# Rescheduling of the attention kernel's start-up and main loop: split f/g projection work across ScalarE and VectorE, per-piece semaphores, moved PSUM scratch, a triple-buffered probability tile and a later attend stage

A Trainium2 kernel in raw Bass, reviewed for correctness before it was run.

## The reference

~~~python
import numpy as np
import jax
import jax.numpy as jnp
def _softmax(x, axis=-1):
    return jax.nn.softmax(x, axis=axis)
def _gelu(x):
    return jax.nn.gelu(x, approximate=True)
def _silu(x):
    return jax.nn.silu(x)
def _sigmoid(x):
    return jax.nn.sigmoid(x)
def _layernorm(x, axis=-1, eps=1e-05):
    m = jnp.mean(x, axis=axis, keepdims=True)
    v = jnp.var(x, axis=axis, keepdims=True)
    return (x - m) / jnp.sqrt(v + eps)
def _scatter_add(tgt, idx, src, axis=0):
    return tgt.at[idx].add(src)
def _segment_sum(src, seg, n):
    return jax.ops.segment_sum(src, seg, n)
kernel_name = 'mk_conv_seq_d1_conv_nhwc256_r4_55cb96'
def setup_inputs(seed: int=0):
    np.random.seed(seed)
    _w = jnp.asarray
    def _rec_inputs():
        import jax
        import jax.numpy as jnp
        _gk = jax.random.key(seed)
        x = 7.22e-05 + 1 * jax.random.normal(jax.random.fold_in(_gk, 1), (8, 16, 16, 64), jnp.float32)
        return x
    x = _rec_inputs()
    def _L0_conv_setup():
        import jax, jax.numpy as jnp
        import numpy as np
        def _l2n(v, eps=1e-12):
            return v / (jnp.linalg.norm(v) + eps)
        def _sn(W, u):
            v = _l2n(W.T @ u)
            u_new = _l2n(W @ v)
            v = jax.lax.stop_gradient(v)
            u_new = jax.lax.stop_gradient(u_new)
            sigma = u_new @ (W @ v)
            return W / sigma
        def _conv1x1(x, W, b, u):
            return jnp.einsum('bhwc,cd->bhwd', x, _sn(W, u)) + b
        key = jax.random.key(seed)
        ks = jax.random.split(key, 14)
        B, H, W, C = (8, 16, 16, 64)
        Cq = C // 8
        s = lambda fan_in: 1.0 / np.sqrt(fan_in)
        return {'x': jax.random.normal(ks[0], (B, H, W, C), jnp.float32), 'Wf': jax.random.normal(ks[1], (C, Cq), jnp.float32) * s(C), 'bf': jnp.zeros((Cq,), jnp.float32), 'uf': jax.random.normal(ks[2], (C,), jnp.float32), 'Wg': jax.random.normal(ks[3], (C, Cq), jnp.float32) * s(C), 'bg': jnp.zeros((Cq,), jnp.float32), 'ug': jax.random.normal(ks[4], (C,), jnp.float32), 'Wh': jax.random.normal(ks[5], (C, C), jnp.float32) * s(C), 'bh': jnp.zeros((C,), jnp.float32), 'uh': jax.random.normal(ks[6], (C,), jnp.float32), 'Wc': jax.random.normal(ks[7], (C, C), jnp.float32) * s(C), 'bc': jnp.zeros((C,), jnp.float32), 'uc': jax.random.normal(ks[8], (C,), jnp.float32), 'gamma': jnp.float32(0.7)}
    _L0_conv_all = _L0_conv_setup()
    _L0_conv_in = {k: v for k, v in _L0_conv_all.items() if k in ('Wf', 'bf', 'uf', 'Wg', 'bg', 'ug', 'Wh', 'bh', 'uh', 'Wc', 'bc', 'uc', 'gamma')}
    del _L0_conv_all
    return {'x': x, 'L0_conv_Wf': _L0_conv_in['Wf'], 'L0_conv_bf': _L0_conv_in['bf'], 'L0_conv_uf': _L0_conv_in['uf'], 'L0_conv_Wg': _L0_conv_in['Wg'], 'L0_conv_bg': _L0_conv_in['bg'], 'L0_conv_ug': _L0_conv_in['ug'], 'L0_conv_Wh': _L0_conv_in['Wh'], 'L0_conv_bh': _L0_conv_in['bh'], 'L0_conv_uh': _L0_conv_in['uh'], 'L0_conv_Wc': _L0_conv_in['Wc'], 'L0_conv_bc': _L0_conv_in['bc'], 'L0_conv_uc': _L0_conv_in['uc'], 'L0_conv_gamma': _L0_conv_in['gamma']}
def reference(x, L0_conv_Wf, L0_conv_bf, L0_conv_uf, L0_conv_Wg, L0_conv_bg, L0_conv_ug, L0_conv_Wh, L0_conv_bh, L0_conv_uh, L0_conv_Wc, L0_conv_bc, L0_conv_uc, L0_conv_gamma):
    import jax
    import jax.numpy as jnp
    def _L0_conv_ref(x, Wf, bf, uf, Wg, bg, ug, Wh, bh, uh, Wc, bc, uc, gamma):
        import jax, jax.numpy as jnp
        import numpy as np
        def _l2n(v, eps=1e-12):
            return v / (jnp.linalg.norm(v) + eps)
        def _sn(W, u):
            v = _l2n(W.T @ u)
            u_new = _l2n(W @ v)
            v = jax.lax.stop_gradient(v)
            u_new = jax.lax.stop_gradient(u_new)
            sigma = u_new @ (W @ v)
            return W / sigma
        def _conv1x1(x, W, b, u):
            return jnp.einsum('bhwc,cd->bhwd', x, _sn(W, u)) + b
        B, H, W, C = x.shape
        N = H * W
        flat = lambda t: t.reshape(B, N, t.shape[-1])
        f = flat(_conv1x1(x, Wf, bf, uf))
        g = flat(_conv1x1(x, Wg, bg, ug))
        h = flat(_conv1x1(x, Wh, bh, uh))
        s = jnp.einsum('bqd,bkd->bqk', g, f)
        beta = jax.nn.softmax(s, axis=-1)
        o = jnp.einsum('bqk,bkc->bqc', beta, h)
        o = o.reshape(B, H, W, C)
        o = _conv1x1(o, Wc, bc, uc)
        return gamma * o + x
    def _gn(v, G=32, eps=1e-05):
        B_, H_, W_, C_ = v.shape
        g = v.reshape(B_, H_, W_, G, C_ // G)
        m = jnp.mean(g, axis=(1, 2, 4), keepdims=True)
        s = jnp.var(g, axis=(1, 2, 4), keepdims=True)
        return ((g - m) / jnp.sqrt(s + eps)).reshape(v.shape)
    def _ln_c(v, eps=1e-06):
        m = jnp.mean(v, axis=-1, keepdims=True)
        s = jnp.var(v, axis=-1, keepdims=True)
        return (v - m) / jnp.sqrt(s + eps)
    def _ln_t(v, eps=1e-05):
        m = jnp.mean(v, axis=-1, keepdims=True)
        s = jnp.var(v, axis=-1, keepdims=True)
        return (v - m) / jnp.sqrt(s + eps)
    def _to_tokens(v):
        B_, H_, W_, C_ = v.shape
        return v.reshape(B_, H_ * W_, C_)
    def _from_tokens(t, like):
        return t.reshape(like.shape)
    x = _L0_conv_ref(x, L0_conv_Wf, L0_conv_bf, L0_conv_uf, L0_conv_Wg, L0_conv_bg, L0_conv_ug, L0_conv_Wh, L0_conv_bh, L0_conv_uh, L0_conv_Wc, L0_conv_bc, L0_conv_uc, L0_conv_gamma)
    return x
_drawn_inputs = setup_inputs
def setup_inputs(seed=0):
    import zlib
    import numpy as np
    out = dict(_drawn_inputs(seed))
    spreads = {'L0_conv_bf': (0.0, 0.8),
     'L0_conv_bg': (0.0, 0.369),
     'L0_conv_bh': (0.0, 0.1),
     'L0_conv_bc': (0.0, 0.1)}
    factors = {'L0_conv_uh': 3.383, 'L0_conv_uc': 3.322}
    for name, (base, spread) in spreads.items():
        noise = np.random.default_rng([zlib.crc32(name.encode()), seed]).standard_normal(out[name].shape)
        drawn = base * np.exp(spread * noise) if base else spread * noise
        out[name] = jnp.asarray(drawn.astype(out[name].dtype))
    for name, factor in factors.items():
        out[name] = (out[name] * factor).astype(out[name].dtype)
    return out
~~~

## The kernel before

This version passed the check below.

~~~python
from contextlib import ExitStack
import numpy as np
import concourse.bass as bass
from concourse import mybir
P = 128
B, N, C, D = 8, 256, 64, 8
CHUNKS = 2
SETS = B // CHUNKS
PAIRS = SETS // 2
J = N // P
ROWS = P // SETS
BLOCKS = ROWS // D
V1 = C + 1
EPS = 1e-12
F32 = mybir.dt.float32
F32R = mybir.dt.float32r
ALU = mybir.AluOpType
ACT = mybir.ActivationFunctionType
AX_X = mybir.AxisListType.X
COLS = {}
_at = 0
for _name, _n in (("w_fg", D), ("w_hc", C), ("u_fg", 1), ("u_hc", 1), ("norm_rhs", 8), ("half", 2), ("b_h", 1),
                  ("w_g", 2 * ROWS), ("w_f", 2 * ROWS), ("bias_g", 1), ("bias_f", 1), ("neg_level_g", 1),
                  ("neg_level_f", 1), ("gamma", 1), ("w_hT", P), ("b_c", C)):
    COLS[_name] = (_at, _at + _n)
    _at += _n
NCONST = _at
NORM_CONST = COLS["w_g"][0]
def attention(nc, xt, x, consts, out):
    x_tok = x.rearrange("(s c) (p j) f -> c p s (j f)", c=CHUNKS, j=J)
    out_tok = out.rearrange("(s c) (p j) f -> c p s (j f)", c=CHUNKS, j=J)
    with ExitStack() as ctx:
        def sb(name, shape, dt=F32):
            return ctx.enter_context(nc.sbuf_tensor(name, shape, dt))
        def bank(name):
            return ctx.enter_context(nc.psum_tensor(name, [P, 512], F32))
        def sem(name):
            return ctx.enter_context(nc.semaphore(name))
        cst = sb("cst", [P, NCONST])
        x_t = sb("x_t", [P, CHUNKS, PAIRS, N])
        x_sb = sb("x_sb", [P, CHUNKS, SETS, J, C])
        y = sb("y", [P, 2])
        junk = sb("junk", [P, D + C])
        twice_norm = sb("twice_norm", [P, 2, 4])
        root = sb("root", [P, 8])
        recip_root = sb("recip_root", [P, 8])
        newton = sb("newton", [P, 8])
        r_y = sb("r_y", [P, 2, 2])
        r_w = sb("r_w", [P, 2, 2])
        r_w1 = sb("r_w1", [P, 2, 2])
        inv_sigma = sb("inv_sigma", [P, 2, 2])
        v_scale = sb("v_scale", [P, 1])
        bias_row = sb("bias_row", [P, C])
        bias_out = sb("bias_out", [P, C])
        w_v = sb("w_v", [P, 2, C])
        gf = sb("gf", [P, CHUNKS, 2, N])
        gf_hi = sb("gf_hi", [P, CHUNKS, 2, N], F32R)
        g_op = sb("g_op", [P, CHUNKS, N], F32R)
        f_lv = sb("f_lv", [P, CHUNKS, N], F32R)
        f_op = sb("f_op", [P, SETS, CHUNKS, N], F32R)
        ident = sb("ident", [P, P])
        neg_ones = sb("neg_ones", [P, P], F32R)
        v_sb = sb("v_sb", [P, CHUNKS, PAIRS, J, 2, V1])
        row_max = sb("row_max", [P, B, J])
        max_diag = sb("max_diag", [P, 2, J, P], F32R)
        p_t = sb("p_t", [P, 2, J, N])
        r_sum = sb("r_sum", [P, B, J])
        o_sb = sb("o_sb", [P, B, J, C])
        warm = sb("warm", [P, 2], mybir.dt.bfloat16)
        table_out = sb("table_out", [P, 1])
        ps_norm = bank("ps_norm")
        ps_gf = [bank("ps_gf0"), bank("ps_gf1")]
        ps_s = [bank("ps_s0"), bank("ps_s1")]
        ps_st = [bank("ps_st0"), bank("ps_st1")]
        ps_v = bank("ps_v")
        def const(name, lo=0, hi=P):
            a, b = COLS[name]
            return cst[lo:hi, a:b]
        norm_consts_in = sem("norm_consts_in")
        consts_in = sem("consts_in")
        xt_in = [sem("xt_in0"), sem("xt_in1")]
        x_in = [sem("x_in0"), sem("x_in1")]
        warm_set = sem("warm_set")
        zeros_set = sem("zeros_set")
        ident_zero = sem("ident_zero")
        ident_set = sem("ident_set")
        ones_set = sem("ones_set")
        t_ready = sem("t_ready")
        y_ready = sem("y_ready")
        norm_rhs_ready = sem("norm_rhs_ready")
        norms_ready = sem("norms_ready")
        roots_ready = sem("roots_ready")
        sigma_step = sem("sigma_step")
        sigma_ready = sem("sigma_ready")
        v_scale_ready = sem("v_scale_ready")
        bias_step = sem("bias_step")
        bias_ready = sem("bias_ready")
        x_bias_ready = sem("x_bias_ready")
        wv_ready = sem("wv_ready")
        wv_copied = sem("wv_copied")
        gf_ready = sem("gf_ready")
        gf_copied = sem("gf_copied")
        hi_ready = sem("hi_ready")
        g_ready = sem("g_ready")
        f_level_ready = sem("f_level_ready")
        f_ready = sem("f_ready")
        v_ready = sem("v_ready")
        v_copied = sem("v_copied")
        scores_ready = sem("scores_ready")
        max_ready = sem("max_ready")
        diag_ready = sem("diag_ready")
        scores_t_ready = sem("scores_t_ready")
        probs_ready = sem("probs_ready")
        out_ready = sem("out_ready")
        recip_ready = sem("recip_ready")
        scaled = sem("scaled")
        summed = sem("summed")
        last_done = sem("last_done")
        stored = sem("stored")
        block = ctx.enter_context(nc.Block())
        def values(ps):
            return ps[:, :].rearrange("p (a j e f) -> p a j e f", a=PAIRS, j=J, e=2)
        norm_rhs = const("norm_rhs").rearrange("p (n a) -> p n a", n=2)
        squares = ps_norm[:, 256:264]
        def outputs(k):
            return ps_gf[k % 2][:, 0:2 * J * V1].rearrange("p (b j f) -> p b j f", b=2, j=J)
        def output(i, j):
            if i == B - 1:
                return [ps_norm, ps_v][j][:, 0:V1]
            return outputs(i // 2)[:, i % 2, j]
        @block.sync
        def _(sp):
            sp.dma_start(cst[:, 0:NORM_CONST], consts[:, 0:NORM_CONST]).then_inc(norm_consts_in, 16)
            sp.dma_start(cst[:, NORM_CONST:], consts[:, NORM_CONST:]).then_inc(consts_in, 16)
            sp.dma_start(x_t[:, 1], xt[:, 1]).then_inc(xt_in[1], 16)
            for c in range(CHUNKS):
                sp.dma_start(x_sb[:, c].rearrange("p s j f -> p s (j f)"), x_tok[c]).then_inc(x_in[c], 16)
            for k in range(B // 2 - 1):
                c, s = divmod(2 * k, SETS)
                sp.wait_ge(summed, k + 1)
                sp.dma_start(out_tok[c][:, s:s + 2],
                             o_sb[:, 2 * k:2 * k + 2].rearrange("p b j f -> p b (j f)")).then_inc(stored, 16)
            for i in (B - 2, B - 1):
                sp.wait_ge(last_done, J * (i - (B - 2)) + J)
                sp.dma_start(out_tok[i // SETS][:, i % SETS],
                             o_sb[:, i].rearrange("p j f -> p (j f)")).then_inc(stored, 16)
            sp.wait_ge(stored, 16 * (B // 2 + 1))
        @block.gpsimd
        def _(pool):
            pool.memset(ident[:, :], 0.0).then_inc(ident_zero, 1)
            pool.wait_ge(ident_zero, 1)
            pool.affine_select(out=ident[:, :], in_=ident[:, :], compare_op=ALU.not_equal, fill=1.0, base=0,
                               pattern=[[-1, P]], channel_multiplier=1).then_inc(ident_set, 1)
            pool.memset(v_sb[:, :, :, :, :, C:V1], 1.0).then_inc(ones_set, 1)
            pool.wait_ge(bias_ready, 1)
            for c in range(CHUNKS):
                pool.wait_ge(x_in[c], 16)
                xs = x_sb[:, c].rearrange("p s j f -> p (s j) f")
                pool.tensor_tensor(xs, xs, bias_out[:, :].unsqueeze(1).to_broadcast([P, SETS * J, C]),
                                   ALU.add).then_inc(x_bias_ready, 1)
            for k in range(B // 2 - 1):
                c, s = divmod(2 * k, SETS)
                pool.wait_ge(scaled, k + 1)
                pool.wait_ge(x_bias_ready, c + 1)
                pool.tensor_tensor(o_sb[:, 2 * k:2 * k + 2], o_sb[:, 2 * k:2 * k + 2], x_sb[:, c, s:s + 2],
                                   ALU.add).then_inc(summed, 1)
        @block.scalar
        def _(act):
            act.dma_start(x_t[:, 0], xt[:, 0]).then_inc(xt_in[0], 16)
            act.wait_ge(warm_set, 1)
            act.activation(table_out[:, :], warm[:, 0:1], ACT.Sqrt)
            act.wait_ge(wv_ready, 1)
            act.wait_ge(zeros_set, 1)
            for e in range(2):
                act.activation(w_v[C * e:C * e + C, e, :], ps_v[C * e:C * e + C, 0:C], ACT.Copy).then_inc(wv_copied, 1)
            act.wait_ge(norms_ready, 1)
            act.activation(root[:, :], squares, ACT.Sqrt).then_inc(roots_ready, 1)
            act.wait_ge(sigma_ready, 1)
            act.wait_ge(consts_in, 16)
            def project(c):
                act.wait_ge(gf_ready, c + 1)
                for n, (name, w) in enumerate((("bias_g", 1), ("bias_f", 0))):
                    act.activation(gf[:, c, n], ps_gf[c][:, N * n:N * n + N], ACT.Identity, bias=const(name),
                                   scale=inv_sigma[:, 0, w:w + 1]).then_inc(gf_copied, 1)
            def copy_values(c):
                act.wait_ge(v_ready, c + 1)
                act.wait_ge(v_scale_ready, 1)
                act.activation(v_sb[:, c, :, :, :, 0:C], values([ps_v, ps_norm][c]), ACT.Copy,
                               scale=v_scale[:, 0:1]).then_inc(v_copied, 1)
            project(0)
            project(1)
            for i in range(B):
                act.wait_ge(scores_t_ready, i + 1)
                if i >= 2:
                    act.wait_ge(out_ready, J * (i - 1))
                act.activation(p_t[:, i % 2].rearrange("p j n -> p (j n)"), ps_st[i % 2][:, :],
                               ACT.Exp).then_inc(probs_ready, 1)
                if i in (0, 1):
                    copy_values(i)
        @block.vector
        def _(dve):
            dve.memset(warm[:, :], 0.0).then_inc(warm_set, 1)
            dve.memset(w_v[:, :, :], 0.0).then_inc(zeros_set, 1)
            dve.memset(neg_ones[:, :].bitcast(F32), -1.0).then_inc(zeros_set, 1)
            dve.memset(f_op[:, :, :, :].bitcast(F32), 0.0).then_inc(zeros_set, 1)
            dve.wait_ge(t_ready, 1)
            dve.wait_ge(norm_consts_in, 16)
            for n, (name, lo, w) in enumerate((("w_fg", 0, D), ("w_hc", D, C))):
                dve.tensor_tensor_reduce(junk[:, lo:lo + w], ps_norm[:, lo:lo + w], const(name), 1.0, 0.0, ALU.mult,
                                         ALU.add, y[:, n:n + 1]).then_inc(y_ready, 1)
            dve.wait_ge(y_ready, 2)
            dve.tensor_tensor(norm_rhs[:, :, 0:2], const("half").unsqueeze(1).to_broadcast([P, 2, 2]),
                              y[:, :].unsqueeze(2).to_broadcast([P, 2, 2]), ALU.mult).then_inc(norm_rhs_ready, 1)
            dve.wait_ge(roots_ready, 1)
            dve.reciprocal(recip_root[:, :], root[:, :]).then_inc(sigma_step, 1)
            dve.wait_ge(sigma_step, 1)
            dve.tensor_tensor(newton[:, :], squares, recip_root[:, :], ALU.mult).then_inc(sigma_step, 1)
            dve.wait_ge(sigma_step, 2)
            dve.tensor_tensor(twice_norm[:, :, :].rearrange("p n a -> p (n a)"), newton[:, :], root[:, :],
                              ALU.add).then_inc(sigma_step, 1)
            dve.wait_ge(sigma_step, 3)
            dve.reciprocal(r_y[:, :, :], twice_norm[:, :, 0:2]).then_inc(sigma_step, 1)
            dve.wait_ge(sigma_step, 4)
            dve.scalar_tensor_tensor(out=r_w[:, :, :], in0=twice_norm[:, :, 2:4], scalar=2 * EPS, in1=r_y[:, :, :],
                                     op0=ALU.add, op1=ALU.mult).then_inc(sigma_step, 1)
            dve.wait_ge(sigma_step, 5)
            dve.tensor_scalar(r_w1[:, :, :], r_w[:, :, :], EPS, 1.0, ALU.mult, ALU.add).then_inc(sigma_step, 1)
            dve.wait_ge(sigma_step, 6)
            dve.tensor_tensor(inv_sigma[:, :, :], r_w1[:, :, :], r_w[:, :, :], ALU.mult).then_inc(sigma_ready, 1)
            dve.wait_ge(sigma_ready, 1)
            dve.tensor_scalar(v_scale[:, :], inv_sigma[:, 1, 0:1], inv_sigma[:, 1, 1:2], const("gamma"), ALU.mult,
                              ALU.mult).then_inc(v_scale_ready, 1)
            dve.scalar_tensor_tensor(out=bias_row[:, :], in0=ps_norm[:, 128:128 + C], scalar=inv_sigma[:, 1, 1:2],
                                     in1=const("b_c"), op0=ALU.mult, op1=ALU.add).then_inc(bias_step, 1)
            dve.wait_ge(bias_step, 1)
            dve.tensor_scalar(bias_out[:, :], bias_row[:, :], const("gamma"), None, ALU.mult).then_inc(bias_ready, 1)
            def split(c):
                dve.wait_ge(gf_copied, 2 * c + 2)
                dve.tensor_copy(gf_hi[:, c], gf[:, c]).then_inc(hi_ready, 1)
                dve.wait_ge(hi_ready, c + 1)
                dve.scalar_tensor_tensor(out=f_lv[:, c], in0=gf_hi[:, c, 1].bitcast(F32), scalar=const("neg_level_f"),
                                         in1=gf[:, c, 1], op0=ALU.mult, op1=ALU.add).then_inc(f_level_ready, 1)
                dve.scalar_tensor_tensor(out=g_op[:, c], in0=gf_hi[:, c, 0].bitcast(F32), scalar=const("neg_level_g"),
                                         in1=gf[:, c, 0], op0=ALU.mult, op1=ALU.add).then_inc(g_ready, 1)
                dve.wait_ge(f_level_ready, c + 1)
                for s in range(SETS):
                    rows = slice(ROWS * s, ROWS * s + ROWS)
                    dve.tensor_copy(f_op[rows, s, c], f_lv[rows, c]).then_inc(f_ready, 1)
            def maxima(i):
                dve.wait_ge(scores_ready, i + 1)
                dve.tensor_reduce(row_max[:, i], ps_s[i % 2][:, :].rearrange("p (j n) -> p j n", j=J), AX_X,
                                  ALU.max).then_inc(max_ready, 1)
            def diagonal(i):
                dve.wait_ge(max_ready, i + 1)
                if i >= 2:
                    dve.wait_ge(scores_t_ready, i - 1)
                dve.tensor_tensor(max_diag[:, i % 2], ident[:, :].unsqueeze(1).to_broadcast([P, J, P]),
                                  row_max[:, i].unsqueeze(2).to_broadcast([P, J, P]), ALU.mult).then_inc(diag_ready, 1)
            def finish(k):
                dve.wait_ge(out_ready, J * (2 * k + 2))
                dve.reciprocal(r_sum[:, 2 * k:2 * k + 2], outputs(k)[:, :, :, C]).then_inc(recip_ready, 1)
                dve.wait_ge(recip_ready, k + 1)
                dve.tensor_tensor(o_sb[:, 2 * k:2 * k + 2], outputs(k)[:, :, :, 0:C],
                                  r_sum[:, 2 * k:2 * k + 2].unsqueeze(3).to_broadcast([P, 2, J, C]),
                                  ALU.mult).then_inc(scaled, 1)
            split(0)
            dve.wait_ge(ident_set, 1)
            maxima(0)
            for i in range(B):
                if i + 1 < B:
                    maxima(i + 1)
                diagonal(i)
                if i == 0:
                    split(1)
                if i % 2 == 1 and i >= 3:
                    finish(i // 2 - 1)
            dve.wait_ge(x_bias_ready, CHUNKS)
            for i in (B - 2, B - 1):
                for j in range(J):
                    dve.wait_ge(out_ready, J * i + (J if i < B - 1 else j + 1))
                    dve.reciprocal(r_sum[:, i, j:j + 1], output(i, j)[:, C:V1]).then_inc(recip_ready, 1)
                    dve.wait_ge(recip_ready, B // 2 - 1 + J * (i - (B - 2)) + j + 1)
                    dve.scalar_tensor_tensor(out=o_sb[:, i, j], in0=output(i, j)[:, 0:C],
                                             scalar=r_sum[:, i, j:j + 1], in1=x_sb[:, i // SETS, i % SETS, j],
                                             op0=ALU.mult, op1=ALU.add).then_inc(last_done, 1)
        @block.tensor
        def _(pe):
            mm = nc.tensor.matmul
            pe.wait_ge(warm_set, 1)
            for _ in range(WARM):
                mm(ps_s[0][:, 0:256], warm[:, 0:1].to_broadcast([P, P]), warm[:, 0:1].to_broadcast([P, 256]),
                   start=True, stop=True)
            pe.wait_ge(norm_consts_in, 16)
            for lo in (0, C):
                rows = (lo, lo + C)
                for u, w, col, n in (("u_fg", "w_fg", 0, D), ("u_hc", "w_hc", D, C)):
                    mm(ps_norm[lo:lo + C, col:col + n], const(u, *rows).to_broadcast([C, C]), const(w, *rows),
                       start=True, stop=True)
            mm(ps_norm[:, 128:128 + C], const("b_h", C, P).to_broadcast([C, P]), const("w_hc", C, P),
               start=True, stop=True).then_inc(t_ready, 1)
            def project(c):
                pe.wait_ge(xt_in[c], 16)
                for n, w in enumerate(("w_g", "w_f")):
                    for a in range(PAIRS):
                        last = mm(ps_gf[c][2 * ROWS * a:2 * ROWS * (a + 1), N * n:N * n + N], const(w), x_t[:, c, a],
                                  start=True, stop=True)
                last.then_inc(gf_ready, 1)
            def values_of(c):
                if c == 0:
                    pe.wait_ge(wv_copied, 2)
                else:
                    pe.wait_ge(bias_step, 1)
                ps = values([ps_v, ps_norm][c])
                for a in range(PAIRS):
                    for j in range(J):
                        last = mm(ps[:, a, j].rearrange("p e f -> p (e f)"), x_t[:, c, a, P * j:P * j + P],
                                  w_v[:, :, :].rearrange("p e f -> p (e f)"), start=True, stop=True)
                last.then_inc(v_ready, 1)
            def scores(i):
                c, s = divmod(i, SETS)
                pe.wait_ge(g_ready, c + 1)
                pe.wait_ge(f_ready, i + 1)
                if i >= 2:
                    pe.wait_ge(max_ready, i - 1)
                for j in range(J):
                    last = mm(ps_s[i % 2][:, N * j:N * j + N], g_op[:, c, P * j:P * j + P], f_op[:, s, c],
                              start=True, stop=True)
                last.then_inc(scores_ready, 1)
            def scores_t(i):
                c, s = divmod(i, SETS)
                if i >= 2:
                    pe.wait_ge(probs_ready, i - 1)
                ps = ps_st[i % 2][:, :].rearrange("p (k n) -> p k n", k=J)
                for k in range(J):
                    mm(ps[:, k], f_op[:, s, c, P * k:P * k + P], g_op[:, c], start=(k == 0), stop=False,
                       skip_group_check=True)
                pe.wait_ge(diag_ready, i + 1)
                for j in range(J):
                    last = mm(ps[:, :, P * j:P * j + P], neg_ones[:, :],
                              max_diag[:, i % 2, j].unsqueeze(1).to_broadcast([P, J, P]), start=False,
                              stop=(j == J - 1), skip_group_check=True)
                last.then_inc(scores_t_ready, 1)
            def attend(i):
                c, s = divmod(i, SETS)
                a, e = divmod(s, 2)
                pe.wait_ge(probs_ready, i + 1)
                pe.wait_ge(v_copied, c + 1)
                if i % 2 == 0:
                    if i >= 4:
                        pe.wait_ge(scaled, i // 2 - 1)
                    else:
                        pe.wait_ge(gf_copied, i + 2)
                if i == 0:
                    pe.wait_ge(ones_set, 1)
                for j in range(J):
                    for k in range(J):
                        last = mm(output(i, j), p_t[:, i % 2, k, P * j:P * j + P],
                                  v_sb[:, c, a, k, e], start=(k == 0), stop=(k == J - 1))
                    last.then_inc(out_ready, 1)
            pe.wait_ge(consts_in, 16)
            mm(ps_v[:, 0:C], const("w_hT", C, P), const("w_hc", C, P), start=True, stop=True).then_inc(wv_ready, 1)
            project(0)
            pe.wait_ge(norm_rhs_ready, 1)
            for n in range(2):
                last = mm(squares[:, 4 * n:4 * n + 4], y[:, n:n + 1].to_broadcast([P, P]), norm_rhs[:, n],
                          start=True, stop=True)
            last.then_inc(norms_ready, 1)
            project(1)
            values_of(0)
            pe.wait_ge(zeros_set, 3)
            scores(0)
            scores(1)
            values_of(1)
            for i in range(B):
                scores_t(i)
                if i + 2 < B:
                    scores(i + 2)
                if i >= 1:
                    attend(i - 1)
            attend(B - 1)
WARM = 15
def pack_constants(Wf, bf, uf, Wg, bg, ug, Wh, bh, uh, Wc, bc, uc, gamma):
    z = np.zeros((P, NCONST), np.float32)
    def col(name):
        return z[:, COLS[name][0]:COLS[name][1]]
    col("w_fg")[:C], col("w_fg")[C:] = Wf, Wg
    col("w_hc")[:C], col("w_hc")[C:] = Wh, Wc
    col("u_fg")[:, 0] = np.concatenate([uf, ug])
    col("u_hc")[:, 0] = np.concatenate([uh, uc])
    for n, u in enumerate((uf, ug, uh, uc)):
        col("norm_rhs")[C * (n % 2):C * (n % 2) + C, 4 * (n // 2) + 2 + n % 2] = u
    col("half")[:C, 0] = 1.0
    col("half")[C:, 1] = 1.0
    col("bias_g")[:, 0] = np.tile(bg, P // D)
    col("bias_f")[:, 0] = np.tile(bf, P // D)
    part = np.arange(P) // D % BLOCKS
    col("neg_level_g")[:, 0] = np.where(part // 2 == 1, -1.0, 0.0)
    col("neg_level_f")[:, 0] = np.where(part % 2 == 1, -1.0, 0.0)
    col("gamma")[:] = gamma
    col("b_h")[C:, 0] = bh
    for e in range(2):
        rows, cols = slice(C * e, C * e + C), slice(ROWS * e, ROWS * e + ROWS)
        col("w_g")[rows, cols] = np.tile(Wg, (1, BLOCKS))
        col("w_f")[rows, cols] = np.tile(Wf, (1, BLOCKS))
        col("w_hT")[C:, C * e:C * e + C] = Wh.T
    col("b_c")[:] = bc
    return z
def kernel(**inputs):
    import numpy as _np
    import concourse.bacc as _bacc
    from concourse.bass_utils import run_bass_kernel_spmd as _run
    a = {k.replace("L0_conv_", ""): _np.asarray(v) for k, v in inputs.items()}
    x = a.pop("x")
    shape = x.shape
    xt = x.reshape(PAIRS, 2, CHUNKS, P, J, C).transpose(1, 5, 2, 0, 4, 3).reshape(P, CHUNKS, PAIRS, N)
    arrays = {"in_xt": _np.ascontiguousarray(xt), "in_x": _np.ascontiguousarray(x.reshape(B, N, C)),
              "in_consts": pack_constants(**a)}
    nc = _bacc.Bacc("TRN2", target_bir_lowering=False, num_devices=1)
    args = [nc.dram_tensor(k, v.shape, F32, kind="ExternalInput").ap() for k, v in arrays.items()]
    out = nc.dram_tensor("out", (B, N, C), F32, kind="ExternalOutput").ap()
    attention(nc, *args, out)
    r = _run(nc, [arrays], core_ids=[0])
    return r.results[0]["out"].reshape(shape)
~~~

## The change

The change shortens the path to the first scores and keeps TensorE busy in the loop. Chunk 0's f projection goes to the `ps_st[0]` bank, so VectorE evacuates it while ScalarE evacuates g, and placing f into `f_op` is shared between the two engines under one semaphore per (chunk, set). The bias product moves to `ps_s[1]`, the norm matmuls go ahead of the projections, and the exp table is loaded early. In the loop, the max subtraction is separated from the transposed scores and `attend` runs two trips behind, with `p_t` widened to three slots.

~~~diff
--- before.py
+++ after.py
@@ -62,13 +62,13 @@
         neg_ones = sb("neg_ones", [P, P], F32R)
         v_sb = sb("v_sb", [P, CHUNKS, PAIRS, J, 2, V1])
         row_max = sb("row_max", [P, B, J])
         max_diag = sb("max_diag", [P, 2, J, P], F32R)
-        p_t = sb("p_t", [P, 2, J, N])
+        p_t = sb("p_t", [P, 3, J, N])
         r_sum = sb("r_sum", [P, B, J])
         o_sb = sb("o_sb", [P, B, J, C])
-        warm = sb("warm", [P, 2], mybir.dt.bfloat16)
-        table_out = sb("table_out", [P, 1])
+        one = nc.const_aps.tensor(1.0, [P, 1], mybir.dt.bfloat16)
+        table_out = sb("table_out", [P, 2])
         ps_norm = bank("ps_norm")
         ps_gf = [bank("ps_gf0"), bank("ps_gf1")]
         ps_s = [bank("ps_s0"), bank("ps_s1")]
         ps_st = [bank("ps_st0"), bank("ps_st1")]
@@ -79,9 +79,8 @@
         norm_consts_in = sem("norm_consts_in")
         consts_in = sem("consts_in")
         xt_in = [sem("xt_in0"), sem("xt_in1")]
         x_in = [sem("x_in0"), sem("x_in1")]
-        warm_set = sem("warm_set")
         zeros_set = sem("zeros_set")
         ident_zero = sem("ident_zero")
         ident_set = sem("ident_set")
         ones_set = sem("ones_set")
@@ -96,15 +95,18 @@
         bias_step = sem("bias_step")
         bias_ready = sem("bias_ready")
         x_bias_ready = sem("x_bias_ready")
         wv_ready = sem("wv_ready")
+        bh_wc_ready = sem("bh_wc_ready")
         wv_copied = sem("wv_copied")
         gf_ready = sem("gf_ready")
-        gf_copied = sem("gf_copied")
-        hi_ready = sem("hi_ready")
+        g_copied = [sem(f"g_copied{c}") for c in range(CHUNKS)]
+        f_copied = [sem(f"f_copied{c}") for c in range(CHUNKS)]
+        g_hi_ready = [sem(f"g_hi_ready{c}") for c in range(CHUNKS)]
+        f_hi_ready = sem("f_hi_ready")
         g_ready = sem("g_ready")
         f_level_ready = sem("f_level_ready")
-        f_ready = sem("f_ready")
+        f_ready = [[sem(f"f_ready{c}{s}") for s in range(SETS)] for c in range(CHUNKS)]
         v_ready = sem("v_ready")
         v_copied = sem("v_copied")
         scores_ready = sem("scores_ready")
         max_ready = sem("max_ready")
@@ -121,8 +123,9 @@
         def values(ps):
             return ps[:, :].rearrange("p (a j e f) -> p a j e f", a=PAIRS, j=J, e=2)
         norm_rhs = const("norm_rhs").rearrange("p (n a) -> p n a", n=2)
         squares = ps_norm[:, 256:264]
+        bh_wc = ps_s[1][:, 0:C]
         def outputs(k):
             return ps_gf[k % 2][:, 0:2 * J * V1].rearrange("p (b j f) -> p b j f", b=2, j=J)
         def output(i, j):
             if i == B - 1:
@@ -166,41 +169,49 @@
                                    ALU.add).then_inc(summed, 1)
         @block.scalar
         def _(act):
             act.dma_start(x_t[:, 0], xt[:, 0]).then_inc(xt_in[0], 16)
-            act.wait_ge(warm_set, 1)
-            act.activation(table_out[:, :], warm[:, 0:1], ACT.Sqrt)
+            act.activation(table_out[:, 0:1], one, ACT.Sqrt)
+            act.wait_ge(norms_ready, 1)
+            act.activation(root[:, :], squares, ACT.Sqrt).then_inc(roots_ready, 1)
+            act.activation(table_out[:, 1:2], one, ACT.Exp)
             act.wait_ge(wv_ready, 1)
             act.wait_ge(zeros_set, 1)
             for e in range(2):
                 act.activation(w_v[C * e:C * e + C, e, :], ps_v[C * e:C * e + C, 0:C], ACT.Copy).then_inc(wv_copied, 1)
-            act.wait_ge(norms_ready, 1)
-            act.activation(root[:, :], squares, ACT.Sqrt).then_inc(roots_ready, 1)
             act.wait_ge(sigma_ready, 1)
-            act.wait_ge(consts_in, 16)
-            def project(c):
+            def project(c, name, n, w):
                 act.wait_ge(gf_ready, c + 1)
-                for n, (name, w) in enumerate((("bias_g", 1), ("bias_f", 0))):
-                    act.activation(gf[:, c, n], ps_gf[c][:, N * n:N * n + N], ACT.Identity, bias=const(name),
-                                   scale=inv_sigma[:, 0, w:w + 1]).then_inc(gf_copied, 1)
+                act.activation(gf[:, c, n], ps_gf[c][:, N * n:N * n + N], ACT.Identity, bias=const(name),
+                               scale=inv_sigma[:, 0, w:w + 1]).then_inc([g_copied, f_copied][n][c], 1)
+            def place_f(c, s):
+                rows = slice(ROWS * s, ROWS * s + ROWS)
+                act.wait_ge(f_level_ready, c + 1)
+                act.wait_ge(zeros_set, 3)
+                act.activation(f_op[rows, s, c], f_lv[rows, c], ACT.Copy).then_inc(f_ready[c][s], 1)
             def copy_values(c):
                 act.wait_ge(v_ready, c + 1)
                 act.wait_ge(v_scale_ready, 1)
                 act.activation(v_sb[:, c, :, :, :, 0:C], values([ps_v, ps_norm][c]), ACT.Copy,
                                scale=v_scale[:, 0:1]).then_inc(v_copied, 1)
-            project(0)
-            project(1)
+            project(0, "bias_g", 0, 1)
+            act.wait_ge(g_copied[0], 1)
+            act.activation(gf_hi[:, 0, 0], gf[:, 0, 0], ACT.Copy).then_inc(g_hi_ready[0], 1)
+            project(1, "bias_f", 1, 0)
+            place_f(0, 1)
+            place_f(0, 2)
+            project(1, "bias_g", 0, 1)
+            place_f(0, 3)
             for i in range(B):
                 act.wait_ge(scores_t_ready, i + 1)
-                if i >= 2:
-                    act.wait_ge(out_ready, J * (i - 1))
-                act.activation(p_t[:, i % 2].rearrange("p j n -> p (j n)"), ps_st[i % 2][:, :],
+                if i >= 3:
+                    act.wait_ge(out_ready, J * (i - 2))
+                act.activation(p_t[:, i % 3].rearrange("p j n -> p (j n)"), ps_st[i % 2][:, :],
                                ACT.Exp).then_inc(probs_ready, 1)
-                if i in (0, 1):
+                if i < CHUNKS:
                     copy_values(i)
         @block.vector
         def _(dve):
-            dve.memset(warm[:, :], 0.0).then_inc(warm_set, 1)
             dve.memset(w_v[:, :, :], 0.0).then_inc(zeros_set, 1)
             dve.memset(neg_ones[:, :].bitcast(F32), -1.0).then_inc(zeros_set, 1)
             dve.memset(f_op[:, :, :, :].bitcast(F32), 0.0).then_inc(zeros_set, 1)
             dve.wait_ge(t_ready, 1)
@@ -227,26 +238,30 @@
             dve.tensor_scalar(r_w1[:, :, :], r_w[:, :, :], EPS, 1.0, ALU.mult, ALU.add).then_inc(sigma_step, 1)
             dve.wait_ge(sigma_step, 6)
             dve.tensor_tensor(inv_sigma[:, :, :], r_w1[:, :, :], r_w[:, :, :], ALU.mult).then_inc(sigma_ready, 1)
             dve.wait_ge(sigma_ready, 1)
-            dve.tensor_scalar(v_scale[:, :], inv_sigma[:, 1, 0:1], inv_sigma[:, 1, 1:2], const("gamma"), ALU.mult,
-                              ALU.mult).then_inc(v_scale_ready, 1)
-            dve.scalar_tensor_tensor(out=bias_row[:, :], in0=ps_norm[:, 128:128 + C], scalar=inv_sigma[:, 1, 1:2],
-                                     in1=const("b_c"), op0=ALU.mult, op1=ALU.add).then_inc(bias_step, 1)
-            dve.wait_ge(bias_step, 1)
-            dve.tensor_scalar(bias_out[:, :], bias_row[:, :], const("gamma"), None, ALU.mult).then_inc(bias_ready, 1)
-            def split(c):
-                dve.wait_ge(gf_copied, 2 * c + 2)
-                dve.tensor_copy(gf_hi[:, c], gf[:, c]).then_inc(hi_ready, 1)
-                dve.wait_ge(hi_ready, c + 1)
+            def output_bias():
+                dve.wait_ge(bh_wc_ready, 1)
+                dve.tensor_scalar(v_scale[:, :], inv_sigma[:, 1, 0:1], inv_sigma[:, 1, 1:2], const("gamma"), ALU.mult,
+                                  ALU.mult).then_inc(v_scale_ready, 1)
+                dve.scalar_tensor_tensor(out=bias_row[:, :], in0=bh_wc, scalar=inv_sigma[:, 1, 1:2],
+                                         in1=const("b_c"), op0=ALU.mult, op1=ALU.add).then_inc(bias_step, 1)
+                dve.wait_ge(bias_step, 1)
+                dve.tensor_scalar(bias_out[:, :], bias_row[:, :], const("gamma"), None, ALU.mult).then_inc(bias_ready, 1)
+            def split_f(c):
+                dve.wait_ge(f_copied[c], 1)
+                dve.tensor_copy(gf_hi[:, c, 1], gf[:, c, 1]).then_inc(f_hi_ready, 1)
+                dve.wait_ge(f_hi_ready, c + 1)
                 dve.scalar_tensor_tensor(out=f_lv[:, c], in0=gf_hi[:, c, 1].bitcast(F32), scalar=const("neg_level_f"),
                                          in1=gf[:, c, 1], op0=ALU.mult, op1=ALU.add).then_inc(f_level_ready, 1)
+            def split_g(c):
+                dve.wait_ge(g_hi_ready[c], 1)
                 dve.scalar_tensor_tensor(out=g_op[:, c], in0=gf_hi[:, c, 0].bitcast(F32), scalar=const("neg_level_g"),
                                          in1=gf[:, c, 0], op0=ALU.mult, op1=ALU.add).then_inc(g_ready, 1)
+            def place_f(c, s):
+                rows = slice(ROWS * s, ROWS * s + ROWS)
                 dve.wait_ge(f_level_ready, c + 1)
-                for s in range(SETS):
-                    rows = slice(ROWS * s, ROWS * s + ROWS)
-                    dve.tensor_copy(f_op[rows, s, c], f_lv[rows, c]).then_inc(f_ready, 1)
+                dve.tensor_copy(f_op[rows, s, c], f_lv[rows, c]).then_inc(f_ready[c][s], 1)
             def maxima(i):
                 dve.wait_ge(scores_ready, i + 1)
                 dve.tensor_reduce(row_max[:, i], ps_s[i % 2][:, :].rearrange("p (j n) -> p j n", j=J), AX_X,
                                   ALU.max).then_inc(max_ready, 1)
@@ -262,17 +277,30 @@
                 dve.wait_ge(recip_ready, k + 1)
                 dve.tensor_tensor(o_sb[:, 2 * k:2 * k + 2], outputs(k)[:, :, :, 0:C],
                                   r_sum[:, 2 * k:2 * k + 2].unsqueeze(3).to_broadcast([P, 2, J, C]),
                                   ALU.mult).then_inc(scaled, 1)
-            split(0)
+            dve.wait_ge(gf_ready, 1)
+            dve.wait_ge(consts_in, 16)
+            dve.tensor_scalar(gf[:, 0, 1], ps_st[0][:, 0:N], inv_sigma[:, 0, 0:1], const("bias_f"), ALU.mult,
+                              ALU.add).then_inc(f_copied[0], 1)
+            split_f(0)
+            split_g(0)
+            place_f(0, 0)
+            output_bias()
             dve.wait_ge(ident_set, 1)
             maxima(0)
             for i in range(B):
                 if i + 1 < B:
                     maxima(i + 1)
                 diagonal(i)
                 if i == 0:
-                    split(1)
+                    split_f(1)
+                    for s in range(SETS):
+                        place_f(1, s)
+                if i == 1:
+                    dve.wait_ge(g_copied[1], 1)
+                    dve.tensor_copy(gf_hi[:, 1, 0], gf[:, 1, 0]).then_inc(g_hi_ready[1], 1)
+                    split_g(1)
                 if i % 2 == 1 and i >= 3:
                     finish(i // 2 - 1)
             dve.wait_ge(x_bias_ready, CHUNKS)
             for i in (B - 2, B - 1):
@@ -285,32 +313,31 @@
                                              op0=ALU.mult, op1=ALU.add).then_inc(last_done, 1)
         @block.tensor
         def _(pe):
             mm = nc.tensor.matmul
-            pe.wait_ge(warm_set, 1)
             for _ in range(WARM):
-                mm(ps_s[0][:, 0:256], warm[:, 0:1].to_broadcast([P, P]), warm[:, 0:1].to_broadcast([P, 256]),
+                mm(ps_s[0][:, 0:256], one.to_broadcast([P, P]), one.to_broadcast([P, 256]),
                    start=True, stop=True)
             pe.wait_ge(norm_consts_in, 16)
             for lo in (0, C):
                 rows = (lo, lo + C)
                 for u, w, col, n in (("u_fg", "w_fg", 0, D), ("u_hc", "w_hc", D, C)):
-                    mm(ps_norm[lo:lo + C, col:col + n], const(u, *rows).to_broadcast([C, C]), const(w, *rows),
-                       start=True, stop=True)
-            mm(ps_norm[:, 128:128 + C], const("b_h", C, P).to_broadcast([C, P]), const("w_hc", C, P),
-               start=True, stop=True).then_inc(t_ready, 1)
+                    last = mm(ps_norm[lo:lo + C, col:col + n], const(u, *rows).to_broadcast([C, C]), const(w, *rows),
+                              start=True, stop=True)
+            last.then_inc(t_ready, 1)
             def project(c):
                 pe.wait_ge(xt_in[c], 16)
                 for n, w in enumerate(("w_g", "w_f")):
                     for a in range(PAIRS):
-                        last = mm(ps_gf[c][2 * ROWS * a:2 * ROWS * (a + 1), N * n:N * n + N], const(w), x_t[:, c, a],
+                        ps = ps_st[0][:, 0:N] if (c, n) == (0, 1) else ps_gf[c][:, N * n:N * n + N]
+                        last = mm(ps[2 * ROWS * a:2 * ROWS * (a + 1)], const(w), x_t[:, c, a],
                                   start=True, stop=True)
                 last.then_inc(gf_ready, 1)
             def values_of(c):
                 if c == 0:
                     pe.wait_ge(wv_copied, 2)
                 else:
-                    pe.wait_ge(bias_step, 1)
+                    pe.wait_ge(sigma_step, 2)
                 ps = values([ps_v, ps_norm][c])
                 for a in range(PAIRS):
                     for j in range(J):
                         last = mm(ps[:, a, j].rearrange("p e f -> p (e f)"), x_t[:, c, a, P * j:P * j + P],
@@ -318,26 +345,29 @@
                 last.then_inc(v_ready, 1)
             def scores(i):
                 c, s = divmod(i, SETS)
                 pe.wait_ge(g_ready, c + 1)
-                pe.wait_ge(f_ready, i + 1)
+                pe.wait_ge(f_ready[c][s], 1)
                 if i >= 2:
                     pe.wait_ge(max_ready, i - 1)
                 for j in range(J):
                     last = mm(ps_s[i % 2][:, N * j:N * j + N], g_op[:, c, P * j:P * j + P], f_op[:, s, c],
                               start=True, stop=True)
                 last.then_inc(scores_ready, 1)
+            def scores_t_bank(i):
+                return ps_st[i % 2][:, :].rearrange("p (k n) -> p k n", k=J)
             def scores_t(i):
                 c, s = divmod(i, SETS)
                 if i >= 2:
                     pe.wait_ge(probs_ready, i - 1)
-                ps = ps_st[i % 2][:, :].rearrange("p (k n) -> p k n", k=J)
+                ps = scores_t_bank(i)
                 for k in range(J):
                     mm(ps[:, k], f_op[:, s, c, P * k:P * k + P], g_op[:, c], start=(k == 0), stop=False,
                        skip_group_check=True)
+            def subtract_maxima(i):
                 pe.wait_ge(diag_ready, i + 1)
                 for j in range(J):
-                    last = mm(ps[:, :, P * j:P * j + P], neg_ones[:, :],
+                    last = mm(scores_t_bank(i)[:, :, P * j:P * j + P], neg_ones[:, :],
                               max_diag[:, i % 2, j].unsqueeze(1).to_broadcast([P, J, P]), start=False,
                               stop=(j == J - 1), skip_group_check=True)
                 last.then_inc(scores_t_ready, 1)
             def attend(i):
@@ -348,36 +378,42 @@
                 if i % 2 == 0:
                     if i >= 4:
                         pe.wait_ge(scaled, i // 2 - 1)
                     else:
-                        pe.wait_ge(gf_copied, i + 2)
+                        pe.wait_ge(g_copied[i // 2], 1)
+                        pe.wait_ge(f_copied[i // 2], 1)
                 if i == 0:
                     pe.wait_ge(ones_set, 1)
                 for j in range(J):
                     for k in range(J):
-                        last = mm(output(i, j), p_t[:, i % 2, k, P * j:P * j + P],
+                        last = mm(output(i, j), p_t[:, i % 3, k, P * j:P * j + P],
                                   v_sb[:, c, a, k, e], start=(k == 0), stop=(k == J - 1))
                     last.then_inc(out_ready, 1)
-            pe.wait_ge(consts_in, 16)
-            mm(ps_v[:, 0:C], const("w_hT", C, P), const("w_hc", C, P), start=True, stop=True).then_inc(wv_ready, 1)
-            project(0)
             pe.wait_ge(norm_rhs_ready, 1)
             for n in range(2):
                 last = mm(squares[:, 4 * n:4 * n + 4], y[:, n:n + 1].to_broadcast([P, P]), norm_rhs[:, n],
                           start=True, stop=True)
             last.then_inc(norms_ready, 1)
+            pe.wait_ge(consts_in, 16)
+            project(0)
+            mm(ps_v[:, 0:C], const("w_hT", C, P), const("w_hc", C, P), start=True, stop=True).then_inc(wv_ready, 1)
+            mm(bh_wc, const("b_h", C, P).to_broadcast([C, P]), const("w_hc", C, P), start=True,
+               stop=True).then_inc(bh_wc_ready, 1)
             project(1)
             values_of(0)
+            values_of(1)
             pe.wait_ge(zeros_set, 3)
             scores(0)
+            pe.wait_ge(bias_step, 1)
             scores(1)
-            values_of(1)
             for i in range(B):
                 scores_t(i)
                 if i + 2 < B:
                     scores(i + 2)
-                if i >= 1:
-                    attend(i - 1)
+                if i >= 2:
+                    attend(i - 2)
+                subtract_maxima(i)
+            attend(B - 2)
             attend(B - 1)
 WARM = 15
 def pack_constants(Wf, bf, uf, Wg, bg, ug, Wh, bh, uh, Wc, bc, uc, gamma):
     z = np.zeros((P, NCONST), np.float32)
~~~

## The check

The check is the build for the chip, then a run in the instruction-level simulator with its race detector on. The run must end, and the outputs must be finite and agree with the reference within bounds. The ways it can end:

A. it passes
B. a data race: two accesses to the same memory (SBUF, PSUM or DRAM) that nothing orders, a PSUM bank conflict among them
C. a semaphore race: a wait that different increments can meet, or an increment or clear that is not ordered with a wait and can change what the wait sees
D. deadlock or hang: instructions wait on each other for ever, whether the build finds the cycle, the simulator stops, or the run times out
E. NaN or inf turns up in an output or on the way
F. wrong values: finite, but they differ from the reference by more than the check allows
G. a read of memory that was never written or still holds another tile's data, or an access out of bounds
H. the build refuses the kernel: no space, an operand or instruction that the hardware rules do not allow, or a check of the builder such as low-precision accumulation
I. the chip stops the program with an error

## The review, before the run

**PSUM banks, in order of risk.**

`ps_st[0]` has a new first use. PE writes columns 0:256 in `project(0)` and VectorE reads them after `dve.wait_ge(gf_ready, 1)`. `scores_t(0)` overwrites them only after `scores(0)` has waited `g_ready` 1. VectorE raises `g_ready` after `split_f(0)` waited `f_copied[0]`, so the read is finished. The `start=(k == 0)` matmul clears the bank's written bits, so stale bits in columns 0:256 do no harm. ScalarE reads `ps_gf[0]` at the same time, which is a different bank.

`ps_s[1]` holds `bh_wc`. VectorE reads it after `bh_wc_ready`, and PE waits `bias_step` 1 before `scores(1)`. Safe.

`ps_norm` is overwritten by `values_of(1)` after `sigma_step` 2, the increment on `newton`, which is the last read of `squares`. ScalarE's root read precedes it through `roots_ready`. `bias_row` no longer reads this bank. Safe.

`ps_v` is rewritten after `wv_copied` 2. `ps_gf[c]` is rewritten by `attend(0)` and `attend(2)` after `g_copied[i // 2]`. For c = 1, `f_copied[1]` also covers ScalarE's read of f. Later reuse waits `scaled` 1 and 2.

Between `scores_t(i)` and `subtract_maxima(i)`, PE writes only `ps_s` or `ps_gf`. The open group in `ps_st[i % 2]` keeps its bits. ScalarE reads the bank only after `scores_t_ready` i+1.

**SBUF reuse.** `p_t` slot i%3 was last read by `attend(i-3)`, whose final increment makes `out_ready` 2(i-2). The code waits `J * (i - 2)` for i >= 3, that is 2, 4, 6, 8, 10. `max_diag` reuse waits `scores_t_ready` i-1, which covers `subtract_maxima(i-2)`. ScalarE's `f_op` writes wait `zeros_set` 3, so they follow the memset. PE waits `f_ready[c][s]` for the exact slice.

**Constants.** ScalarE dropped `consts_in`, but it reads `bias_g` after `gf_ready`, which PE raises after its own `consts_in` wait. The earlier version ordered `gamma` on VectorE by the same kind of chain.

**Semaphores.** Each `f_ready[c][s]`, `g_copied[c]`, `f_copied[c]` and `g_hi_ready[c]` has one increment and waits of 1. `f_hi_ready` and `f_level_ready` reach 2 from VectorE alone. `sigma_step` is serial on VectorE. No counter mixes engines.

**Deadlock.** At start-up, `scores(0)` needs `g_ready`, hence ScalarE's `g_hi_ready[0]`, hence `sigma_ready` and `gf_ready` 1, all issued earlier. `scores(1)` needs `place_f(0, 1)`, which follows a wait for `gf_ready` 2, also earlier on PE.

In trip 2, `scores(4)` needs `g_ready` 2, `f_ready[1][0]` and `max_ready` 3, all from VectorE trips 0 and 1. `finish(0)` in VectorE trip 3 needs `out_ready` 4, given by `attend(1)` in PE trip 3. PE's `subtract_maxima(3)` needs only `diagonal(3)`, which precedes `finish(0)`. `exp(7)` needs `out_ready` 10 from `attend(4)` in PE trip 6. The chain ends.

**Uninitialised data.** `one` replaces `warm` with no wait in the block. It relies on the builder's constants being set before the block starts. Both `f_op` and `g_op` are fully written before PE reads them.

**Numerics.** VectorE's `tensor_scalar` computes x·`inv_sigma[:, 0, 0:1]` + `bias_f`, as ScalarE did. Indices n and w agree at every call.

**Least trusted place.** ScalarE now writes F32R (`gf_hi[:, 0, 0]`, `f_op`) and reads F32R (`f_lv`). The earlier version did this only on VectorE. If ScalarE did not round `gf_hi`, the low part of g in chunk 0 would become zero and scores would fall to single F32R precision. If the build refused F32R input there, it would stop. The engine computes in fp32 and converts by output dtype, and `f_lv` is already rounded, so acceptance is likelier.

A 79%, B 4%, C 2%, D 2%, E 1%, F 4%, G 2%, H 5%, I 1%.

Forecast: A

## The result

The version passed the check.

## An earlier try

An earlier version of this change failed with a semaphore race:

~~~text
SemaphoreRace: Activation (I-107) increments semaphore 126:f_copied from 1 to 2 and is not ordered after DVE (I-176)'s wait for it >= 1, which can be met by DVE (I-174) (incremented it to 1) and also by this update: on hardware the wait may pass after either.
~~~

From that version to this one:

~~~diff
--- before.py
+++ after.py
@@ -99,13 +99,13 @@
         bh_wc_ready = sem("bh_wc_ready")
         wv_copied = sem("wv_copied")
         gf_ready = sem("gf_ready")
-        g_copied = sem("g_copied")
-        f_copied = sem("f_copied")
-        g_hi_ready = sem("g_hi_ready")
+        g_copied = [sem(f"g_copied{c}") for c in range(CHUNKS)]
+        f_copied = [sem(f"f_copied{c}") for c in range(CHUNKS)]
+        g_hi_ready = [sem(f"g_hi_ready{c}") for c in range(CHUNKS)]
         f_hi_ready = sem("f_hi_ready")
         g_ready = sem("g_ready")
         f_level_ready = sem("f_level_ready")
-        f_ready = [sem(f"f_ready{s}") for s in range(SETS)]
+        f_ready = [[sem(f"f_ready{c}{s}") for s in range(SETS)] for c in range(CHUNKS)]
         v_ready = sem("v_ready")
         v_copied = sem("v_copied")
         scores_ready = sem("scores_ready")
@@ -182,20 +182,20 @@
             def project(c, name, n, w):
                 act.wait_ge(gf_ready, c + 1)
                 act.activation(gf[:, c, n], ps_gf[c][:, N * n:N * n + N], ACT.Identity, bias=const(name),
-                               scale=inv_sigma[:, 0, w:w + 1]).then_inc([g_copied, f_copied][n], 1)
+                               scale=inv_sigma[:, 0, w:w + 1]).then_inc([g_copied, f_copied][n][c], 1)
             def place_f(c, s):
                 rows = slice(ROWS * s, ROWS * s + ROWS)
                 act.wait_ge(f_level_ready, c + 1)
                 act.wait_ge(zeros_set, 3)
-                act.activation(f_op[rows, s, c], f_lv[rows, c], ACT.Copy).then_inc(f_ready[s], 1)
+                act.activation(f_op[rows, s, c], f_lv[rows, c], ACT.Copy).then_inc(f_ready[c][s], 1)
             def copy_values(c):
                 act.wait_ge(v_ready, c + 1)
                 act.wait_ge(v_scale_ready, 1)
                 act.activation(v_sb[:, c, :, :, :, 0:C], values([ps_v, ps_norm][c]), ACT.Copy,
                                scale=v_scale[:, 0:1]).then_inc(v_copied, 1)
             project(0, "bias_g", 0, 1)
-            act.wait_ge(g_copied, 1)
-            act.activation(gf_hi[:, 0, 0], gf[:, 0, 0], ACT.Copy).then_inc(g_hi_ready, 1)
+            act.wait_ge(g_copied[0], 1)
+            act.activation(gf_hi[:, 0, 0], gf[:, 0, 0], ACT.Copy).then_inc(g_hi_ready[0], 1)
             project(1, "bias_f", 1, 0)
             place_f(0, 1)
             place_f(0, 2)
@@ -248,19 +248,19 @@
                 dve.wait_ge(bias_step, 1)
                 dve.tensor_scalar(bias_out[:, :], bias_row[:, :], const("gamma"), None, ALU.mult).then_inc(bias_ready, 1)
             def split_f(c):
-                dve.wait_ge(f_copied, c + 1)
+                dve.wait_ge(f_copied[c], 1)
                 dve.tensor_copy(gf_hi[:, c, 1], gf[:, c, 1]).then_inc(f_hi_ready, 1)
                 dve.wait_ge(f_hi_ready, c + 1)
                 dve.scalar_tensor_tensor(out=f_lv[:, c], in0=gf_hi[:, c, 1].bitcast(F32), scalar=const("neg_level_f"),
                                          in1=gf[:, c, 1], op0=ALU.mult, op1=ALU.add).then_inc(f_level_ready, 1)
             def split_g(c):
-                dve.wait_ge(g_hi_ready, c + 1)
+                dve.wait_ge(g_hi_ready[c], 1)
                 dve.scalar_tensor_tensor(out=g_op[:, c], in0=gf_hi[:, c, 0].bitcast(F32), scalar=const("neg_level_g"),
                                          in1=gf[:, c, 0], op0=ALU.mult, op1=ALU.add).then_inc(g_ready, 1)
             def place_f(c, s):
                 rows = slice(ROWS * s, ROWS * s + ROWS)
                 dve.wait_ge(f_level_ready, c + 1)
-                dve.tensor_copy(f_op[rows, s, c], f_lv[rows, c]).then_inc(f_ready[s], 1)
+                dve.tensor_copy(f_op[rows, s, c], f_lv[rows, c]).then_inc(f_ready[c][s], 1)
             def maxima(i):
                 dve.wait_ge(scores_ready, i + 1)
                 dve.tensor_reduce(row_max[:, i], ps_s[i % 2][:, :].rearrange("p (j n) -> p j n", j=J), AX_X,
@@ -281,7 +281,7 @@
             dve.wait_ge(gf_ready, 1)
             dve.wait_ge(consts_in, 16)
             dve.tensor_scalar(gf[:, 0, 1], ps_st[0][:, 0:N], inv_sigma[:, 0, 0:1], const("bias_f"), ALU.mult,
-                              ALU.add).then_inc(f_copied, 1)
+                              ALU.add).then_inc(f_copied[0], 1)
             split_f(0)
             split_g(0)
             place_f(0, 0)
@@ -297,8 +297,8 @@
                     for s in range(SETS):
                         place_f(1, s)
                 if i == 1:
-                    dve.wait_ge(g_copied, 2)
-                    dve.tensor_copy(gf_hi[:, 1, 0], gf[:, 1, 0]).then_inc(g_hi_ready, 1)
+                    dve.wait_ge(g_copied[1], 1)
+                    dve.tensor_copy(gf_hi[:, 1, 0], gf[:, 1, 0]).then_inc(g_hi_ready[1], 1)
                     split_g(1)
                 if i % 2 == 1 and i >= 3:
                     finish(i // 2 - 1)
@@ -346,7 +346,7 @@
             def scores(i):
                 c, s = divmod(i, SETS)
                 pe.wait_ge(g_ready, c + 1)
-                pe.wait_ge(f_ready[s], c + 1)
+                pe.wait_ge(f_ready[c][s], 1)
                 if i >= 2:
                     pe.wait_ge(max_ready, i - 1)
                 for j in range(J):
@@ -379,8 +379,8 @@
                     if i >= 4:
                         pe.wait_ge(scaled, i // 2 - 1)
                     else:
-                        pe.wait_ge(g_copied, i // 2 + 1)
-                        pe.wait_ge(f_copied, i // 2 + 1)
+                        pe.wait_ge(g_copied[i // 2], 1)
+                        pe.wait_ge(f_copied[i // 2], 1)
                 if i == 0:
                     pe.wait_ge(ones_set, 1)
                 for j in range(J):
~~~

## Why

**Counters, where the earlier try decides.** Chunk 0's f is copied out of PSUM by VectorE, and chunk 1's f by ScalarE through `project(1, "bias_f", 1, 0)`. The earlier try counted both on one `f_copied`. By elimination, the message names `split_f(0)`'s wait: in that version it is the only VectorE wait for `f_copied` >= 1. The increments are VectorE's `tensor_scalar` and ScalarE's `project(1, "bias_f", 1, 0)`, the only ones on their engines.

ScalarE's increment was not ordered after that wait, so on hardware the count of 1 could have come from ScalarE. The `tensor_copy` into `gf_hi[:, c, 1]` could then have started while VectorE's own write of `gf[:, 0, 1]` was unfinished. The Trainium skill's page "VectorE: DVE Perf Modes" says program order alone does not make a same-engine read after write safe.

The diff to the passing version changes only the semaphores: `dve.wait_ge(f_copied[c], 1)` now has exactly one possible increment. That separates failure from pass.

By reading, `f_ready[s]` had the same defect for sets 2 and 3. VectorE's chunk 1 copy was not ordered after ScalarE's chunk 0 copy or after PE's wait in `scores(2)` or `scores(3)`. The tool message shown does not name it, and `f_ready` alone was not run. The old `g_hi_ready` looks safe by reading, because VectorE raised the second count after its own first wait; `g_copied` had one writer. Splitting those two may not have been necessary.

**`ps_norm`.** `values_of(1)` overwrites the bank after `pe.wait_ge(sigma_step, 2)`. The second increment belongs to `newton`, the last reader of `squares`, and ScalarE's root comes before it through `roots_ready`. This early wait is possible because `bh_wc` moved to `ps_s[1]`. Had `bias_row` still read `ps_norm`, `values_of(1)` could have overwritten its input.

**`ps_s[1]` and `ps_st[0]`.** PE waits `bias_step` 1 before `scores(1)`, so `bh_wc` has been read. `scores_t(0)` follows `scores(0)`, which waits `g_ready` 1. VectorE raises that after `split_f(0)`, hence after the projection in `ps_st[0]` was read.

**The split accumulation group.** Between `scores_t(i)` and `subtract_maxima(i)` PE now issues `scores(i + 2)` and `attend(i - 2)`. These write `ps_s` and `ps_gf`, never `ps_st[i % 2]`. A matmul with `start=True` into that bank would clear the written bits of the quadrants it writes, and there, outside its own columns, the subtraction would overwrite scores instead of adding to them (not run).

**`p_t`.** Slot i % 3 was last read by `attend(i - 3)`, which brings `out_ready` to 2(i - 2), the value ScalarE waits for. This wait is also implied: `subtract_maxima(i)` follows `attend(i - 2)` on PE, and ScalarE already waits for `scores_t_ready` i + 1. By the same reasoning two slots would have been ordered (not run).

**No cycle.** In code order on PE, `attend(1)` stands in trip 3 before `subtract_maxima(3)`. On VectorE, `diagonal(3)` stands before `finish(0)`. `finish(0)` waits for `attend(1)`, and `subtract_maxima(3)` waits for `diagonal(3)`, so both advance. Likewise `finish(1)` needs `attend(3)` in PE trip 5, and `attend(6)`, after the loop, needs `scaled` 2 from `finish(1)`.

**Not settled.** What sets the constant behind `one` before the block is not in the code; the run only shows no complaint. The pass shows that F32R writes on ScalarE build and agree within bounds, not how much precision margin remains.

## On a chip

The simulator pass leaves open whether ScalarE's conversion of `gf_hi[:, 0, 0]` to F32R on a chip matches the simulator's; nothing shown settles that. The skill page on PSUM says that two engines on one bank and quadrant at once raise an error. By the code, the concurrent start-up reads use different banks (`ps_gf[0]` for ScalarE, `ps_st[0]` for VectorE).

## The review in hindsight

The forecast was right. The deciding step is in the semaphore paragraph: "Each `f_ready[c][s]`, `g_copied[c]`, `f_copied[c]` and `g_hi_ready[c]` has one increment and waits of 1", closed by "No counter mixes engines." The earlier try failed on exactly that property.

There are two small flaws. The paragraph states the property without saying what it protects: chunk 0 and chunk 1 of f are produced by different engines, so a shared counter would let one stand in for the other. On `p_t`, the review counted the `out_ready` wait correctly but did not notice that `scores_t_ready` already implies it, because `attend(i - 2)` precedes `subtract_maxima(i)` on PE.

The least trusted place, F32R on ScalarE, was a fair doubt that no line of the kernel could close; the pass closed it for the build and for values within bounds.

## What to carry to other kernels

When work that one engine did is divided between two, list every semaphore that counts it and name the engine behind each increment. If a later increment from another engine is not ordered after an earlier wait or after the increment which that wait counts, that wait can be met by the wrong one; a semaphore for each piece, with one increment, leaves one increment that can meet the wait. When a reader of a PSUM bank moves elsewhere, move its wait to the new bank's next writer and find the old bank's last remaining reader before relaxing that bank's wait.
